# Second layer: router weights, softplus and the shared-expert stage rebalanced over ScalarE, VectorE and GpSimd

A Trainium2 kernel in raw Bass, reviewed for correctness before it was run.

## The reference

~~~python
import numpy as np
import jax
import jax.numpy as jnp
def _softmax(x, axis=-1):
    return jax.nn.softmax(x, axis=axis)
def _gelu(x):
    return jax.nn.gelu(x, approximate=True)
def _silu(x):
    return jax.nn.silu(x)
def _sigmoid(x):
    return jax.nn.sigmoid(x)
def _layernorm(x, axis=-1, eps=1e-05):
    m = jnp.mean(x, axis=axis, keepdims=True)
    v = jnp.var(x, axis=axis, keepdims=True)
    return (x - m) / jnp.sqrt(v + eps)
def _scatter_add(tgt, idx, src, axis=0):
    return tgt.at[idx].add(src)
def _segment_sum(src, seg, n):
    return jax.ops.segment_sum(src, seg, n)
kernel_name = 'mk_prb_d2_jaxref_r8_6e8930'
def setup_inputs(seed: int=0):
    np.random.seed(seed)
    _w = jnp.asarray
    def _L0_attn_setup():
        import jax, jax.numpy as jnp
        import numpy as np
        from jax import lax
        B, S, D = (4, 512, 128)
        EPS = 1e-06
        def gate_loop_operator(k, v, q, a):
            def binary_operator(e_i, e_j):
                a_i, kv_i = e_i
                a_j, kv_j = e_j
                return (a_j * a_i, a_j * kv_i + kv_j)
            kv = (k * v).astype(jnp.complex64)
            _, y = lax.associative_scan(binary_operator, (a, kv), axis=1)
            return q * jnp.real(y)
        key = jax.random.key(seed)
        ks = jax.random.split(key, 8)
        std = 0.01
        return {'x': jax.random.normal(ks[0], (B, S, D), dtype=jnp.float32), 'wq': jax.random.normal(ks[1], (D, D), dtype=jnp.float32) * std, 'wk': jax.random.normal(ks[2], (D, D), dtype=jnp.float32) * std, 'wv': jax.random.normal(ks[3], (D, D), dtype=jnp.float32) * std, 'wa': jax.random.normal(ks[4], (D, 2 * D), dtype=jnp.float32) * std, 'wg': jax.random.normal(ks[5], (D, D), dtype=jnp.float32) * std, 'wo': jax.random.normal(ks[6], (D, D), dtype=jnp.float32) * std, 'rms_scale': jnp.ones((D,), dtype=jnp.float32)}
    _L0_attn_in = _L0_attn_setup()
    def _L0_ffn_setup():
        import jax, jax.numpy as jnp
        import numpy as np
        TOP_K = 2
        key = jax.random.key(seed)
        k1, k2, k3, k4 = jax.random.split(key, 4)
        B, S, H, F, E = (2, 256, 128, 352, 8)
        hidden_states = jax.random.normal(k1, (B, S, H), dtype=jnp.float32)
        wqkv = jax.random.normal(k2, (3 * E, H), dtype=jnp.float32) * 0.02
        w1 = jax.random.normal(k3, (E, 2 * F, H), dtype=jnp.float32) * 0.02
        w2 = jax.random.normal(k4, (E, H, F), dtype=jnp.float32) * 0.02
        return {'hidden_states': hidden_states, 'wqkv': wqkv, 'w1': w1, 'w2': w2}
    _L0_ffn_in = _L0_ffn_setup()
    def _L1_attn_setup():
        import jax, jax.numpy as jnp
        import numpy as np
        B, T, H, N = (4, 256, 128, 16)
        DT_MIN, DT_MAX = (0.001, 0.1)
        A_INIT_MIN, A_INIT_MAX = (0.5, 2.0)
        def _inv_softplus(x):
            return x + jnp.log(-jnp.expm1(-x))
        def _reference_tuple_inner(x, A_log, B_mat, C_mat, D_vec, W_dt, b_dt):
            u = x
            A = -jnp.exp(A_log)
            dt = jax.nn.softplus(jnp.einsum('bth,gh->btg', u, W_dt) + b_dt)
            state0 = jnp.zeros((u.shape[0], A_log.shape[0], A_log.shape[1]), dtype=u.dtype)
            def step(state, inp):
                dt_t, u_t = inp
                dtA = dt_t[..., None]
                A_bar = jnp.exp(dtA * A)
                state = A_bar * state + dtA * B_mat * u_t[..., None]
                y_t = jnp.einsum('bhn,hn->bh', state, C_mat) + D_vec * u_t
                return (state, y_t)
            state_final, ys = jax.lax.scan(step, state0, (dt.transpose(1, 0, 2), u.transpose(1, 0, 2)))
            out = ys.transpose(1, 0, 2)
            return (out, state_final)
        key = jax.random.key(seed)
        kx, ka, kb, kc, kw, kdt = jax.random.split(key, 6)
        x = jax.random.normal(kx, (B, T, H), dtype=jnp.float32)
        A_log = jax.random.uniform(ka, (H, N), minval=np.log(A_INIT_MIN), maxval=np.log(A_INIT_MAX), dtype=jnp.float32)
        B_mat = 0.02 * jax.random.normal(kb, (H, N), dtype=jnp.float32)
        C_mat = 0.02 * jax.random.normal(kc, (H, N), dtype=jnp.float32)
        D_vec = jnp.ones((H,), dtype=jnp.float32)
        W_dt = 0.02 * jax.random.normal(kw, (H, H), dtype=jnp.float32)
        b_dt = _inv_softplus(jax.random.uniform(kdt, (H,), minval=DT_MIN, maxval=DT_MAX, dtype=jnp.float32))
        return {'x': x, 'A_log': A_log, 'B_mat': B_mat, 'C_mat': C_mat, 'D_vec': D_vec, 'W_dt': W_dt, 'b_dt': b_dt}
    _L1_attn_in = _L1_attn_setup()
    def _L1_ffn_setup():
        import jax, jax.numpy as jnp
        import numpy as np
        B, S, D = (4, 64, 128)
        E, K, H = (64, 8, 32)
        ES, HS = (2, 256)
        key = jax.random.key(seed)
        ks = jax.random.split(key, 8)
        scale = 0.02
        rn = lambda k, shape, s: jax.random.normal(k, shape, jnp.float32) * s
        return {'x': rn(ks[0], (B, S, D), 1.0), 'router_w': rn(ks[1], (D, E), scale), 'router_b': jnp.zeros((E,), jnp.float32), 'w1': rn(ks[2], (E, D, H), scale), 'b1': jnp.zeros((E, H), jnp.float32), 'w2': rn(ks[3], (E, H, D), scale), 'b2': jnp.zeros((E, D), jnp.float32), 'sw1': rn(ks[4], (ES, D, HS), scale), 'sb1': jnp.zeros((ES, HS), jnp.float32), 'sw2': rn(ks[5], (ES, HS, D), scale), 'sb2': jnp.zeros((ES, D), jnp.float32)}
    _L1_ffn_in = _L1_ffn_setup()
    _d = {'L0_attn_x': _L0_attn_in['x'], 'L0_attn_wq': _L0_attn_in['wq'], 'L0_attn_wk': _L0_attn_in['wk'], 'L0_attn_wv': _L0_attn_in['wv'], 'L0_attn_wa': _L0_attn_in['wa'], 'L0_attn_wg': _L0_attn_in['wg'], 'L0_attn_wo': _L0_attn_in['wo'], 'L0_attn_rms_scale': _L0_attn_in['rms_scale'], 'L0_ffn_wqkv': _L0_ffn_in['wqkv'], 'L0_ffn_w1': _L0_ffn_in['w1'], 'L0_ffn_w2': _L0_ffn_in['w2'], 'L1_attn_A_log': _L1_attn_in['A_log'], 'L1_attn_B_mat': _L1_attn_in['B_mat'], 'L1_attn_C_mat': _L1_attn_in['C_mat'], 'L1_attn_D_vec': _L1_attn_in['D_vec'], 'L1_attn_W_dt': _L1_attn_in['W_dt'], 'L1_attn_b_dt': _L1_attn_in['b_dt'], 'L1_ffn_router_w': _L1_ffn_in['router_w'], 'L1_ffn_router_b': _L1_ffn_in['router_b'], 'L1_ffn_w1': _L1_ffn_in['w1'], 'L1_ffn_b1': _L1_ffn_in['b1'], 'L1_ffn_w2': _L1_ffn_in['w2'], 'L1_ffn_b2': _L1_ffn_in['b2'], 'L1_ffn_sw1': _L1_ffn_in['sw1'], 'L1_ffn_sb1': _L1_ffn_in['sb1'], 'L1_ffn_sw2': _L1_ffn_in['sw2'], 'L1_ffn_sb2': _L1_ffn_in['sb2']}
    _x0 = _d['L0_attn_x']
    _d['L0_attn_x'] = jax.random.normal(jax.random.fold_in(jax.random.key(seed), 1), (4, 512, 128), dtype=_x0.dtype)
    del _x0
    return _d
def reference(L0_attn_x, L0_attn_wq, L0_attn_wk, L0_attn_wv, L0_attn_wa, L0_attn_wg, L0_attn_wo, L0_attn_rms_scale, L0_ffn_wqkv, L0_ffn_w1, L0_ffn_w2, L1_attn_A_log, L1_attn_B_mat, L1_attn_C_mat, L1_attn_D_vec, L1_attn_W_dt, L1_attn_b_dt, L1_ffn_router_w, L1_ffn_router_b, L1_ffn_w1, L1_ffn_b1, L1_ffn_w2, L1_ffn_b2, L1_ffn_sw1, L1_ffn_sb1, L1_ffn_sw2, L1_ffn_sb2):
    def _L0_attn_ref(x, wq, wk, wv, wa, wg, wo, rms_scale):
        import jax, jax.numpy as jnp
        import numpy as np
        from jax import lax
        B, S, D = (4, 512, 128)
        EPS = 1e-06
        def gate_loop_operator(k, v, q, a):
            def binary_operator(e_i, e_j):
                a_i, kv_i = e_i
                a_j, kv_j = e_j
                return (a_j * a_i, a_j * kv_i + kv_j)
            kv = (k * v).astype(jnp.complex64)
            _, y = lax.associative_scan(binary_operator, (a, kv), axis=1)
            return q * jnp.real(y)
        xn = x * lax.rsqrt(jnp.mean(x * x, axis=-1, keepdims=True) + EPS) * rms_scale
        q = xn @ wq
        k = xn @ wk
        v = xn @ wv
        a = xn @ wa
        g = xn @ wg
        a_r, a_i = jnp.split(a, 2, axis=-1)
        a_c = lax.complex(a_r, a_i)
        magnitude = jax.nn.sigmoid(jnp.abs(a_c))
        phase = jnp.angle(a_c)
        a_c = magnitude * jnp.exp(1j * phase)
        y = gate_loop_operator(k, v, q, a_c)
        y = y * jax.nn.silu(g)
        return y @ wo
    def _L0_ffn_ref(hidden_states, wqkv, w1, w2):
        import jax, jax.numpy as jnp
        import numpy as np
        TOP_K = 2
        b, s, h = hidden_states.shape
        E = w1.shape[0]
        mixed = hidden_states @ wqkv.T
        q, k, v = jnp.split(mixed, 3, axis=-1)
        q = q.astype(jnp.float32)
        k = k.astype(jnp.float32)
        v = v.astype(jnp.float32)
        attn = jax.nn.softmax(q[..., :, None] * k[..., None, :], axis=-1)
        logits = jnp.einsum('bsej,bsj->bse', attn, v).reshape(-1, E)
        top_logits, idx = jax.lax.top_k(logits, TOP_K)
        scores = jax.nn.softmax(top_logits.astype(jnp.float32), axis=-1).astype(hidden_states.dtype)
        N = b * s
        x = hidden_states.reshape(N, h)
        token_ids = jnp.repeat(jnp.arange(N), TOP_K)
        expert_ids = idx.reshape(-1)
        x_rep = x[token_ids]
        out = jnp.zeros_like(x_rep)
        for e in range(E):
            h1 = x_rep @ w1[e].T
            a, g = jnp.split(h1, 2, axis=-1)
            he = jax.nn.silu(a) * g @ w2[e].T
            out = out + jnp.where((expert_ids == e)[:, None], he, jnp.zeros((), out.dtype))
        out = out * scores.reshape(-1, 1)
        combined = out.reshape(N, TOP_K, h).sum(axis=1)
        return combined.reshape(b, s, h)
    def _L1_attn_ref(x, A_log, B_mat, C_mat, D_vec, W_dt, b_dt):
        import jax, jax.numpy as jnp
        import numpy as np
        B, T, H, N = (4, 256, 128, 16)
        DT_MIN, DT_MAX = (0.001, 0.1)
        A_INIT_MIN, A_INIT_MAX = (0.5, 2.0)
        def _inv_softplus(x):
            return x + jnp.log(-jnp.expm1(-x))
        def _reference_tuple_inner(x, A_log, B_mat, C_mat, D_vec, W_dt, b_dt):
            u = x
            A = -jnp.exp(A_log)
            dt = jax.nn.softplus(jnp.einsum('bth,gh->btg', u, W_dt) + b_dt)
            state0 = jnp.zeros((u.shape[0], A_log.shape[0], A_log.shape[1]), dtype=u.dtype)
            def step(state, inp):
                dt_t, u_t = inp
                dtA = dt_t[..., None]
                A_bar = jnp.exp(dtA * A)
                state = A_bar * state + dtA * B_mat * u_t[..., None]
                y_t = jnp.einsum('bhn,hn->bh', state, C_mat) + D_vec * u_t
                return (state, y_t)
            state_final, ys = jax.lax.scan(step, state0, (dt.transpose(1, 0, 2), u.transpose(1, 0, 2)))
            out = ys.transpose(1, 0, 2)
            return (out, state_final)
        return _reference_tuple_inner(x, A_log, B_mat, C_mat, D_vec, W_dt, b_dt)[0]
    def _L1_ffn_ref(x, router_w, router_b, w1, b1, w2, b2, sw1, sb1, sw2, sb2):
        import jax, jax.numpy as jnp
        import numpy as np
        B, S, D = (4, 64, 128)
        E, K, H = (64, 8, 32)
        ES, HS = (2, 256)
        b_, s_, d_ = x.shape
        xf = x.reshape(-1, d_)
        probs = jax.nn.softmax(xf @ router_w + router_b, axis=-1)
        tw, ti = jax.lax.top_k(probs, K)
        tw = tw / jnp.sum(tw, axis=-1, keepdims=True)
        def body(acc, p):
            W1, B1, W2, B2, e = p
            h = jax.nn.silu(xf @ W1 + B1) @ W2 + B2
            cw = jnp.sum(jnp.where(ti == e, tw, 0.0), axis=-1)
            return (acc + cw[:, None] * h, None)
        routed, _ = jax.lax.scan(body, jnp.zeros_like(xf), (w1, b1, w2, b2, jnp.arange(w1.shape[0])))
        def shared_mlp(W1, B1, W2, B2):
            return jax.nn.silu(xf @ W1 + B1) @ W2 + B2
        shared = jnp.sum(jax.vmap(shared_mlp)(sw1, sb1, sw2, sb2), axis=0)
        return (routed + shared).reshape(b_, s_, d_)
    x = L0_attn_x
    xn = _layernorm(x, axis=-1)
    x = x + _L0_attn_ref(xn, L0_attn_wq, L0_attn_wk, L0_attn_wv, L0_attn_wa, L0_attn_wg, L0_attn_wo, L0_attn_rms_scale) + _L0_ffn_ref(xn, L0_ffn_wqkv, L0_ffn_w1, L0_ffn_w2)
    xn = _layernorm(x, axis=-1)
    x = x + _L1_attn_ref(xn, L1_attn_A_log, L1_attn_B_mat, L1_attn_C_mat, L1_attn_D_vec, L1_attn_W_dt, L1_attn_b_dt) + _L1_ffn_ref(xn, L1_ffn_router_w, L1_ffn_router_b, L1_ffn_w1, L1_ffn_b1, L1_ffn_w2, L1_ffn_b2, L1_ffn_sw1, L1_ffn_sb1, L1_ffn_sw2, L1_ffn_sb2)
    return x
_drawn_inputs = setup_inputs
def setup_inputs(seed=0):
    import zlib
    import numpy as np
    out = dict(_drawn_inputs(seed))
    spreads = {'L0_attn_rms_scale': (1.0, 0.6),
     'L1_attn_D_vec': (1.0, 0.2),
     'L1_ffn_router_b': (0.0, 0.586),
     'L1_ffn_b1': (0.0, 0.8),
     'L1_ffn_b2': (0.0, 0.442),
     'L1_ffn_sb1': (0.0, 1.916),
     'L1_ffn_sb2': (0.0, 0.334)}
    factors = {'L0_attn_wq': 8.0,
     'L0_attn_wk': 8.0,
     'L0_attn_wv': 8.0,
     'L0_attn_wa': 8.0,
     'L0_attn_wg': 8.0,
     'L0_attn_wo': 8.0,
     'L0_ffn_wqkv': 8.0,
     'L0_ffn_w1': 8.0,
     'L0_ffn_w2': 8.0,
     'L1_attn_A_log': 8.0,
     'L1_attn_B_mat': 64.0,
     'L1_attn_C_mat': 64.0,
     'L1_attn_W_dt': 64.0,
     'L1_attn_b_dt': 64.0,
     'L1_ffn_router_w': 3.553,
     'L1_ffn_w1': 8.0,
     'L1_ffn_w2': 8.0,
     'L1_ffn_sw1': 5.927}
    for name, (base, spread) in spreads.items():
        noise = np.random.default_rng([zlib.crc32(name.encode()), seed]).standard_normal(out[name].shape)
        drawn = base * np.exp(spread * noise) if base else spread * noise
        out[name] = jnp.asarray(drawn.astype(out[name].dtype))
    for name, factor in factors.items():
        out[name] = (out[name] * factor).astype(out[name].dtype)
    return out
~~~

## The kernel before

This version passed the check below.

Parts that the change does not touch are left out, as marked.

~~~python
import math
from contextlib import ExitStack
import concourse.bass as bass
from concourse import mybir
ALU = mybir.AluOpType
ACT = mybir.ActivationFunctionType
AX = mybir.AxisListType.X
F32 = mybir.dt.float32
F32R = mybir.dt.float32r
BF16 = mybir.dt.bfloat16
P = 128
TB = 512
ROUND_TURN = 1.5 * 2.0 ** 10
ROUND_INT = 1.5 * 2.0 ** 23
V_RMS, V_D, V_BDT, V_SB2, V_SB1, V_B1 = 0, 1, 2, 3, 5, 9
N_VEC = 25
class Chain:
    def __init__(self, eng, sem, at=0):
        self.eng, self.sem, self.base, self.n = eng, sem, at, 0
    def __call__(self, ins):
        ins.then_inc(self.sem, 1)
        self.n += 1
# ... lines 23 to 25 left out
def program(nc, x, wq, wk, wv, wa, wg, wo, rms_scale, wqkv, w1, w2, A_log, B_mat, C_mat, D_vec, W_dt, b_dt,
            router_w, router_b, rw1, rb1, rw2, rb2, sw1, sb1, sw2, sb2, out):
    NB, T, D = x.shape
    NTOK = NB * T
    NT = NTOK // P
    TPB = TB // P
    E0, F2, _ = w1.shape
    F = F2 // 2
    FT = [(s, min(P, F - s)) for s in range(0, F, P)]
    NF = len(FT)
    E1, _, H1 = rw1.shape
    GE = P // H1
    NG = E1 // GE
    NS = A_log.shape[1]
    ES, _, HS = sw1.shape
    NSH = ES * HS // P
    LN_EPS, RMS_EPS = 1e-5, 1e-6
    TOPK = 2
# ... lines 44 to 48 left out
    with ExitStack() as ctx:
        def sb(name, shape, dt=F32):
            return ctx.enter_context(nc.sbuf_tensor(name, shape, dt))
        def sem(name):
            return ctx.enter_context(nc.semaphore(name))
# ... lines 54 to 91 left out
        qkv = sb("qkv", [P, NT, 3 * E0])
        pair = sb("pair", [P, NT, E0 * E0])
        pair2 = sb("pair2", [P, NT, E0 * E0])
        rsm = sb("rsm", [P, 4, NT, E0])
# ... lines 96 to 109 left out
        y_t = xn_tok[:].rearrange("p a b -> p (a b)")
        dt_t = sb("dt_t", [P, NTOK])
        win_t = sb("win_t", [P, NTOK])
        cw_b2 = sb("cw_b2", [E1, 2, TB])
# ... lines 114 to 119 left out
        psum = ctx.enter_context(nc.psum_tensor("psum", [P, 8, TB], F32))
# ... lines 121 to 127 left out
        out_done = sem("out_done")
        consts_ready = sem("consts_ready")
        var_ready, root_ready, rms_ready = sem("var_ready"), sem("root_ready"), sem("rms_ready")
        tok_ready = sem("tok_ready")
        small_turned, small_hi, small_copied = sem("small_turned"), sem("small_hi"), sem("small_copied")
        weights_split = sem("weights_split")
        turned, hi_ready, lo_ready = sem("turned"), sem("hi_ready"), sem("lo_ready")
        qkv_t_made, qkv_t_copied = sem("qkv_t_made"), sem("qkv_t_copied")
        qkv_made, qkv_copied = sem("qkv_made"), sem("qkv_copied")
        r0_arg, r0_exp = sem("r0_arg"), sem("r0_exp")
        e_turned, e_copied, e_split, w2_ready = sem("e_turned"), sem("e_copied"), sem("e_split"), sem("w2_ready")
        a_made, g_made, silu_done, gated = sem("a_made"), sem("g_made"), sem("silu_done"), sem("gated")
        o_made, o_added = sem("o_made"), sem("o_added")
        att_pe, att_act, att_dve, att_pool = sem("att_pe"), sem("att_act"), sem("att_dve"), sem("att_pool")
        dt_made, dt_left, sp_exp, sp_log = sem("dt_made"), sem("dt_left"), sem("sp_exp"), sem("sp_log")
        sp_poly, win_ready = sem("sp_poly"), sem("win_ready")
        lg_made, lg_biased = sem("lg_made"), sem("lg_biased")
        logits_made, r1_arg, r1_exp = sem("logits_made"), sem("r1_arg"), sem("r1_exp")
        cw_ready, cw_turned, cw_copied, cw_split = sem("cw_ready"), sem("cw_turned"), sem("cw_copied"), sem("cw_split")
        sh_made, sh_silu, sh_used, b2_used = sem("sh_made"), sem("sh_silu"), sem("sh_used"), sem("b2_used")
        g_split, h_made, cwx_made = sem("g_split"), sem("h_made"), sem("cwx_made")
        tanh_done, c1_done, hid_done, g_out = sem("tanh_done"), sem("c1_done"), sem("hid_done"), sem("g_out")
        decay_ready, scanned, weighted, y_added = sem("decay_ready"), sem("scanned"), sem("weighted"), sem("y_added")
        y_done, sum_ready, sum_turned, x2_ready = (
            sem("y_done"), sem("sum_ready"), sem("sum_turned"), sem("x2_ready"))
        def product(pe, acc, w_hi, w_lo, m_hi, m_lo):
            pe.matmul(acc, w_hi, m_hi, start=True, stop=False)
            pe.matmul(acc, w_lo, m_hi, start=False, stop=False)
            return pe.matmul(acc, w_hi, m_lo, start=False, stop=True)
        def blk(buf, b):
            return buf[:, b * TB:(b + 1) * TB]
        act_passed, pool_passed = sem("act_passed"), sem("pool_passed")
        NBLK = NB
        EPI = 2
        STEPS = EPI * NBLK * NF
        OUTS = EPI * NBLK
        N_ATT_PE, N_ATT_ACT, N_ATT_DVE, N_ATT_POOL = 7, 16, 25, 4
        CW_STEPS = (3, 4, 7, 8)
        GPI = 2
        GSTEPS = GPI * NBLK
        hid_ring = [hid[:, r, 0, :] for r in range(2)]
        c1_ring = [hid[:, r, 1, :] for r in range(2)]
        RING = 4
        decay_ring = [at[n] for n in ("k", "kv", "m2", "mag")]
        state_ring = [at[n] for n in ("ar", "ai", "decay", "theta")]
        term_ring = [at[n] for n in ("sq", "neg", "q", "s0")]
        softplus_bufs = [[at[n] for n in names] for names in (
            ("s0", "s1", "q"), ("m2", "decay", "mag"), ("k", "kv", "ar"), ("ai", "neg", "sq"))]
        A = {n: a[:, :] for n, a in at.items()}
        qkv_t = hid[:, :, :, :].rearrange("p a b t -> p (a b t)")[0:3 * E0, :]
        block = ctx.enter_context(nc.Block())
        @block.sync
        def _(sp):
            def load_expert(e, j):
                for half in range(2):
                    r0 = half * F
                    sp.dma_start(e_raw1[j][:, half * NF:half * NF + 2, :],
                                 w1[e, r0:r0 + 2 * P, :].rearrange("... (c p) d -> ... p c d", p=P)
                                 ).then_inc(e_in[j], 16)
                    sp.dma_start(e_raw1[j][0:FT[2][1], half * NF + 2, :],
                                 w1[e, r0 + 2 * P:r0 + F, :]).then_inc(e_in[j], 16)
                sp.dma_start(e_raw2[j][:, :], w2[e, :, :]).then_inc(e_in[j], 16)
            def load_group(g, j):
                load_group_w1(g, j)
                load_group_w2(g, j)
            def load_group_w1(g, j):
                sp.dma_start(g_raw1[j][:, :, :], rw1[bass.ds(g * GE, GE), :, :].rearrange("e d h -> d e h")
                             ).then_inc(g_in[j], 16)
            def load_group_w2(g, j):
                sp.dma_start(g_w2[j][:, :], rw2[bass.ds(g * GE, GE), :, :].rearrange("e h d -> (e h) d")
                             ).then_inc(g_w2_in[j], 16)
            for b in range(NB):
                sp.dma_start(res[:, b * TPB:(b + 1) * TPB, :], x_v[:, b * TPB:(b + 1) * TPB, :]).then_inc(x_in[b], 16)
            sp.dma_start(turn_raw[0:3 * E0, 0, :], wqkv).then_inc(turn_in, 16)
            sp.dma_start(turn_raw[:, 1, :], W_dt).then_inc(turn_in, 16)
# ... lines 203 to 210 left out
            load_expert(0, 0)
            for n, w in enumerate((wk, wv, None, None, wg, wq)):
                if w is not None:
                    sp.dma_start(proj_raw[:, n, :], w).then_inc(proj_in, 16)
            sp.dma_start(proj_raw[:, 2:4, :], wa.rearrange("d (c h) -> d c h", h=P)).then_inc(proj_in, 16)
# ... lines 216 to 243 left out
        def _(pool):
# ... lines 245 to 284 left out
            for j in range(GPI):
                pool.wait_ge(g_in[j], 16)
                split_group(j)
            n0 = own.n
            def turn(i, last):
                nonlocal own
                own = Chain(pool, pool_own, i * 3 * EPI + n0)
                def attend(out, a, b, op):
                    pool.nop().then_inc(pool_passed, 1)
                    pool.tensor_tensor(out, a, b, op).then_inc(att_pool, 1)
                def dve_step(n):
                    pool.wait_ge(att_dve, i * N_ATT_DVE + 1 + n)
                def next_expert(j):
                    pool.wait_ge(e_copied, i * 2 * EPI + 2 * EPI + 2 * j + 1)
                    pool.wait_ge(g_made, i * STEPS + (j + 1) * NBLK * NF)
                    pool.nop().then_inc(pool_passed, 1)
                    expert_w1(j)
                    pool.wait_ge(e_copied, i * 2 * EPI + 2 * EPI + 2 * j + 2)
                    pool.wait_ge(o_made, i * OUTS + (j + 1) * NBLK + 2)
                    pool.nop().then_inc(pool_passed, 1)
                    expert_w2(j)
                pool.wait_ge(att_act, i * N_ATT_ACT + 1 + 9)
                attend(A["q"], A["q"], A["sq"], ALU.mult)
                dve_step(12)
                attend(A["ai"], A["theta"], A["ar"], ALU.subtract)
                if not last:
                    next_expert(0)
                dve_step(18)
                attend(A["mag"], A["kv"], A["neg"], ALU.mult)
                dve_step(20)
                attend(A["ai"], A["ai"], A["neg"], ALU.mult)
                if not last:
                    next_expert(1)
            with pool.Fori(0, NB - 1) as i:
                turn(i, False)
            turn(NB - 1, True)
            own = Chain(pool, pool_own, n0 + (NB - 1) * 3 * EPI)
            for b in range(NBLK):
                pool.wait_ge(sp_exp, b + 1)
                e, _, p = softplus_bufs[b]
                own(pool.tensor_scalar(p[:, :], e[:, :], -1.0 / 4, 1.0 / 3, ALU.mult, ALU.add))
                own(pool.tensor_tensor(p[:, :], p[:, :], e[:, :], ALU.mult))
                own(pool.tensor_scalar(p[:, :], p[:, :], 1.0, -1.0 / 2, ALU.mult, ALU.add))
                own(pool.tensor_tensor(p[:, :], p[:, :], e[:, :], ALU.mult))
                own(pool.tensor_scalar(p[:, :], p[:, :], 1.0, 1.0, ALU.mult, ALU.add))
                own(pool.tensor_tensor(p[:, :], p[:, :], e[:, :], ALU.mult))
                pool.nop().then_inc(sp_poly, 1)
            pool.wait_ge(cw_turned, NBLK)
            own(pool.tensor_scalar(y_t, u_t, vec_t[:, V_D:V_D + 1], 0.0, ALU.mult, ALU.add))
            n0 = own.base + own.n
            def group_turn(i, last):
                own = Chain(pool, pool_own, i * (GSTEPS + 3 * GPI) + n0)
                for s in range(GSTEPS):
                    j, tb = divmod(s, NBLK)
                    pool.wait_ge(weighted, i * GSTEPS + s + 1 + RING)
                    pool.nop().then_inc(pool_passed, 1)
                    own(pool.tensor_tensor(blk(y_t, tb), blk(y_t, tb), term_ring[s % RING][:, :], ALU.add))
                    pool.nop().then_inc(y_added, 1)
                    if s % NBLK == NBLK - 1 and not last:
                        pool.wait_ge(g_in[j], i * 16 + 32)
                        pool.wait_ge(cwx_made, i * GSTEPS + (j + 1) * NBLK)
                        own_split(own, i, j)
            def own_split(own, i, j):
                src = g_raw1[j][:, :, :].rearrange("p e h -> p (e h)")
                pool.nop().then_inc(pool_passed, 1)
                own(pool.tensor_scalar(g_hi[j][:, :], src, 1.0, 0.0, ALU.mult, ALU.add))
                own(pool.tensor_tensor(g_lo[j][:, :], src, g_hi[j][:, :].bitcast(F32), ALU.subtract))
                own(pool.tensor_copy(sel_now[j][:, :], sel[:, bass.ds((i * GPI + GPI + j) * P, P)]))
                pool.nop().then_inc(g_split, 1)
            pool.nop().then_inc(y_added, RING)
            with pool.Fori(0, NG // GPI - 1) as i:
                group_turn(i, False)
            group_turn(NG // GPI - 1, True)
            pool.nop().then_inc(y_done, 1)
        @block.scalar
        def _(act):
# ... lines 361 to 370 left out
            for b in range(NBLK):
                act.wait_ge(turned, b + 1)
                act.activation(blk(xn_hi, b), ps[b][:, :], ACT.Copy).then_inc(hi_ready, 1)
            def copy_w1(j, before):
                act.wait_ge(e_turned, before + 1)
# ... lines 376 to 384 left out
            for b in range(NBLK):
                act.wait_ge(qkv_t_made, b + 1)
                act.activation(blk(qkv_t, b), ps[b][0:3 * E0, :], ACT.Copy).then_inc(qkv_t_copied, 1)
            act.nop().then_inc(silu_done, 2)
            act.nop().then_inc(att_act, 1)
            copy_w1(0, 0)
            copy_w2(0, 0, 4)
            act.wait_ge(r0_arg, 1)
            act.activation(pair[:, :, :], pair[:, :, :], ACT.Exp).then_inc(r0_exp, 1)
            act.wait_ge(rms_ready, 1)
            act.wait_ge(tok_ready, NT)
            for t in range(NT):
                act.activation(xr_tok[:, t, :], xn_tok[:, t, :], ACT.Copy, scale=nrm[:, 5, t:t + 1]
                               ).then_inc(tok_ready, 1)
            copy_w1(1, 2)
            copy_w2(1, 2, 5)
            for b in range(NBLK):
                act.wait_ge(turned, NBLK + b + 1)
                act.activation(blk(xr_hi, b), ps[4 + b][:, :], ACT.Identity,
                               scale=vec_t[:, V_RMS:V_RMS + 1]).then_inc(hi_ready, 1)
            act.wait_ge(r0_arg, 2)
            act.activation(rsm[:, 1, :, :], rsm[:, 1, :, :], ACT.Exp).then_inc(r0_exp, 1)
            act.wait_ge(late_in, 16 * 8)
            own(act.activation(ssm_a[:, :], ssm_raw[:, 0, :], ACT.Exp))
            own(act.activation(ssm_a[:, :], ssm_a[:, :], ACT.Copy, scale=-1.0))
            own(act.activation(b1_half[:, :], vec_t[:, V_B1:V_B1 + NG], ACT.Copy, scale=0.5))
            n0 = own.n
            def turn(i, last):
# ... lines 413 to 419 left out
                def attention(s):
# ... lines 421 to 427 left out
                    if s == 6:
                        pe_step(4)
                        att(act.activation(A["ai"], ps[7][:, :], ACT.Copy))
                        att(act.activation(A["m2"], A["ai"], ACT.Square))
                        att(act.activation(A["neg"], A["ar"], ACT.Abs))
                    if s == 8:
                        pe_step(5)
# ... lines 435 to 444 left out
                    if s == 17:
                        dve_step(17)
                        att(act.activation(A["m2"], A["theta"], ACT.Abs))
                        att(act.activation(A["mag"], A["theta"], ACT.Sin, scale=math.pi))
                        att(act.activation(A["k"], A["m2"], ACT.Sin, scale=-math.pi, bias=half_pi[:, 0:1]))
                        att(act.activation(A["theta"], A["mag"], ACT.Square))
                        att(act.activation(A["m2"], A["theta"], ACT.Copy, scale=-2.0, bias=1.0))
                for s in range(STEPS):
                    M = FT[s % NF][1]
                    act.wait_ge(a_made, i * STEPS + s + 1)
                    act.wait_ge(gated, i * STEPS + s + 1)
                    act.activation(sil[0:M, s % 2, :], ps[s % 2][0:M, :], ACT.Silu).then_inc(silu_done, 1)
                    attention(s)
                    if last:
                        continue
                    copied = (i + 1) * 2 * EPI
                    if s == 12:
                        act.wait_ge(e_split, i * EPI + 1)
                        copy_w1(0, copied)
                    if s == 15:
                        act.wait_ge(w2_ready, i * EPI + 1)
                        copy_w2(0, copied, 6)
                    if s == 18:
                        act.wait_ge(e_split, i * EPI + 2)
                        copy_w1(1, copied + 2)
                    if s == 21:
                        act.wait_ge(w2_ready, i * EPI + 2)
                        copy_w2(1, copied + 2, 7)
                assert att.n == N_ATT_ACT
            with act.Fori(0, NB - 1) as i:
                turn(i, False)
            turn(NB - 1, True)
            own = Chain(act, act_own, n0 + (NB - 1) * 3 * EPI)
            act.activation(warm[:, 0:1], half_pi[:, :], ACT.Sqrt)
            act.wait_ge(var_ready, 3)
            act.activation(nrm[:, 1, :], nrm[:, 0, :], ACT.Sqrt).then_inc(root_ready, 1)
            act.activation(warm[:, 1:2], half_pi[:, :], ACT.Exp)
            for b in range(NBLK):
                act.wait_ge(turned, 2 * NBLK + b + 1)
                own(act.activation(blk(u_t, b), ps[b][:, :], ACT.Copy))
                act.activation(blk(xn_hi, b), blk(u_t, b), ACT.Copy).then_inc(hi_ready, 1)
            for b in range(NBLK):
                act.wait_ge(dt_made, b + 1)
                own(act.activation(blk(dt_t, b), ps[4 + b][:, :], ACT.Identity, bias=vec_t[:, V_BDT:V_BDT + 1]))
                act.nop().then_inc(dt_left, 1)
            for b in range(NBLK):
                e = softplus_bufs[b][0]
                own(act.activation(e[:, :], blk(dt_t, b), ACT.Abs))
                own(act.activation(e[:, :], e[:, :], ACT.Exp, scale=-1.0))
                act.nop().then_inc(sp_exp, 1)
            act.wait_ge(r1_arg, 1)
            act.activation(pair[:, :, :], pair[:, :, :], ACT.Exp).then_inc(r1_exp, 1)
            for b in range(NBLK):
                e, l, _ = softplus_bufs[b]
                act.activation(l[:, :], e[:, :], ACT.Ln, bias=1.0).then_inc(sp_log, 1)
            def copy_cw(b):
                act.wait_ge(cw_turned, b + 1)
                if b >= 2:
                    act.wait_ge(b2_used, b - 1)
                act.activation(cw_b2[:, b % 2, :], ps[b % 2][0:E1, :], ACT.Copy, scale=2.0).then_inc(cw_copied, 1)
            for c in range(NSH * NBLK):
                k, tb = divmod(c, NBLK)
                for b, at_step in enumerate(CW_STEPS):
                    if c == at_step:
                        copy_cw(b)
                act.wait_ge(sh_made, c + 1)
                if c >= 2:
                    act.wait_ge(sh_used, c - 1)
                act.activation(hid[:, c % 2, 2, :], ps[2 + c % 2][:, :], ACT.Silu,
                               bias=vec_t[:, V_SB1 + k:V_SB1 + k + 1]).then_inc(sh_silu, 1)
            act.activation(warm[:, 2:3], half_pi[:, :], ACT.Exp)
            act.nop().then_inc(tanh_done, 2)
            act.nop().then_inc(weighted, RING)
            def decay(i, s):
                act.wait_ge(scanned, i * GSTEPS + s + 1)
                act.nop().then_inc(act_passed, 1)
                act.activation(decay_ring[s % RING][:, :], blk(dt_t, s % NBLK), ACT.Exp,
                               scale=ssm_a[:, bass.ds(i * GPI + s // NBLK, 1)]).then_inc(decay_ready, 1)
            def group_turn(i, last):
                for s in range(GSTEPS):
                    g = i * GPI + s // NBLK
                    act.wait_ge(h_made, i * GSTEPS + s + 1)
                    act.wait_ge(c1_done, i * GSTEPS + s + 1)
                    act.nop().then_inc(act_passed, 1)
                    act.activation(sil[:, s % 2, :], ps[s % 2][:, :], ACT.Tanh, scale=0.5,
                                   bias=b1_half[:, bass.ds(g, 1)]).then_inc(tanh_done, 1)
                    if s + 2 < GSTEPS:
                        decay(i, s + 2)
                    elif not last:
                        decay(i + 1, s + 2 - GSTEPS)
                    act.wait_ge(scanned, i * GSTEPS + s + 1 + RING)
                    act.wait_ge(y_added, i * GSTEPS + s + 1)
                    act.nop().then_inc(act_passed, 1)
                    act.activation(term_ring[s % RING][:, :], state_ring[s % RING][:, :], ACT.Copy,
                                   scale=ssm_cb[:, bass.ds(g, 1)]).then_inc(weighted, 1)
            act.wait_ge(win_ready, NBLK)
            for s in range(2):
                decay(0, s)
            with act.Fori(0, NG // GPI - 1) as i:
                group_turn(i, False)
            group_turn(NG // GPI - 1, True)
        @block.vector
        def _(dve):
            own = Chain(dve, dve_own)
            def norm_stats(layer, done=0):
# ... lines 550 to 558 left out
                own.wait()
                own(dve.tensor_scalar(nrm[:, 0, :], mv[:, :, 1], LN_EPS, None, ALU.add))
                dve.nop().then_inc(var_ready, 1)
            norm_stats(0)
# ... lines 563 to 565 left out
            own(dve.tensor_tensor(nrm[:, 3, :], nrm[:, 3, :], nrm[:, 2, :], ALU.mult))
            own(dve.tensor_scalar(nrm[:, 3, :], nrm[:, 3, :], RMS_EPS, None, ALU.add))
            dve.nop().then_inc(var_ready, 1)
            for t in range(NT):
# ... lines 570 to 579 left out
            for b in range(NBLK):
                dve.wait_ge(hi_ready, b + 1)
                dve.tensor_tensor(blk(xn_lo, b), ps[b][:, :], blk(xn_hi, b).bitcast(F32), ALU.subtract
                                  ).then_inc(lo_ready, 1)
            dve.wait_ge(qkv_made, 1)
# ... lines 585 to 588 left out
            def over_e(a):
                return a[:, :, :, None].to_broadcast([P, NT, E0, E0])
            def over_j(a):
                return a[:, :, None, :].to_broadcast([P, NT, E0, E0])
            pr = pair[:, :, :].rearrange("p t (e j) -> p t e j", j=E0)
            pr2 = pair2[:, :, :].rearrange("p t (e j) -> p t e j", j=E0)
            q, k, v = (qkv[:, :, n * E0:(n + 1) * E0] for n in range(3))
# ... lines 596 to 622 left out
            for b in range(NBLK):
                dve.wait_ge(hi_ready, NBLK + b + 1)
                dve.scalar_tensor_tensor(blk(xr_lo, b), ps[4 + b][:, :], vec_t[:, V_RMS:V_RMS + 1],
                                         blk(xr_hi, b).bitcast(F32), ALU.mult, ALU.subtract).then_inc(lo_ready, 1)
            dve.wait_ge(r0_exp, 2)
            own(dve.tensor_tensor(ex, ex, chosen, ALU.mult))
            own(dve.tensor_reduce(rrow[:, 1, :], ex, AX, ALU.add))
            own(dve.reciprocal(rrow[:, 2, :], rrow[:, 1, :]))
            own(dve.tensor_tensor(score0[:, :, :], ex, rrow[:, 2, :, None].to_broadcast([P, NT, E0]), ALU.mult))
            dve.nop().then_inc(o_added, 2)
            def gate(i, s):
                tb, ft = divmod(s % (NBLK * NF), NF)
                M = FT[ft][1]
# ... lines 636 to 745 left out
            for b in range(NBLK):
                dve.wait_ge(hi_ready, 2 * NBLK + b + 1)
                dve.tensor_tensor(blk(xn_lo, b), blk(u_t, b), blk(xn_hi, b).bitcast(F32), ALU.subtract
                                  ).then_inc(lo_ready, 1)
            dve.wait_ge(late_in, 16 * 8)
            top = rsm[:, 0, :, :]
            for b in range(NBLK):
                dve.wait_ge(lg_made, b + 1)
                if b >= 2:
                    dve.wait_ge(logits_made, b - 1)
                dve.tensor_scalar(cw_b2[:, b % 2, :], ps[b][0:E1, :], rbias[:, 0:1], None, ALU.add
                                  ).then_inc(lg_biased, 1)
            logits = psum[:, 0:2, :].rearrange("p b (t e) -> p (b t) e", e=E1)
            dve.wait_ge(logits_made, NBLK)
            for t in range(NT):
                dve.max(top[:, t, :], logits[:, t, :]).then_inc(dve_own, 1)
            own.n += NT
            own.wait()
            for t in range(NT):
                dve.match_replace(pair2[:, t, :], top[:, t, :], logits[:, t, :], -3.0e38).then_inc(dve_own, 1)
            own.n += NT
            own.wait()
            own(dve.tensor_tensor(pair2[:, :, :], logits, pair2[:, :, :], ALU.not_equal))
            own(dve.tensor_tensor(pair[:, :, :], logits, top[:, :, 0:1].to_broadcast([P, NT, E1]), ALU.subtract))
            dve.nop().then_inc(r1_arg, 1)
            dve.wait_ge(r1_exp, 1)
            own(dve.tensor_tensor(pair[:, :, :], pair[:, :, :], pair2[:, :, :], ALU.mult))
            own(dve.tensor_reduce(rrow[:, 0, :], pair[:, :, :], AX, ALU.add))
            own(dve.reciprocal(rrow[:, 1, :], rrow[:, 0, :]))
            own(dve.tensor_scalar(rrow[:, 1, :], rrow[:, 1, :], 0.5, None, ALU.mult))
            dve.wait_ge(turned, 3 * NBLK)
            for n in range(2):
                own(dve.tensor_tensor(xn_tok[:, :, n * E1:(n + 1) * E1], pair[:, :, :],
                                      rrow[:, 1, :, None].to_broadcast([P, NT, E1]), ALU.mult))
            dve.nop().then_inc(cw_ready, 1)
            def split_cw(b):
                dve.wait_ge(cw_turned, b + 1)
                dve.wait_ge(cw_copied, b + 1)
                own(dve.tensor_copy(blk(cw_hl, b), ps[b % 2][:, :]))
                low = cw_hl[E1:P, b * TB:(b + 1) * TB]
                own(dve.tensor_tensor(low, ps[b % 2][E1:P, :], low.bitcast(F32), ALU.subtract))
                dve.nop().then_inc(cw_split, 1)
            def softplus(b):
                e, l, p = softplus_bufs[b]
                mask = at["theta"]
                dve.wait_ge(sp_log, b + 1)
                dve.wait_ge(sp_poly, b + 1)
                own(dve.tensor_scalar(mask[:, :], e[:, :], 2.0 ** -6, None, ALU.is_lt))
                own(dve.copy_predicated(l[:, :], mask[:, :].bitcast(mybir.dt.uint32), p[:, :]))
                own(dve.scalar_tensor_tensor(blk(dt_t, b), blk(dt_t, b), 0.0, l[:, :], ALU.max, ALU.add))
                own(dve.tensor_tensor(blk(win_t, b), blk(dt_t, b), blk(u_t, b), ALU.mult))
                dve.nop().then_inc(win_ready, 1)
            for half in (0, 2):
                split_cw(half)
                split_cw(half + 1)
                softplus(half)
                softplus(half + 1)
            dve.nop().then_inc(c1_done, 2)
            dve.nop().then_inc(hid_done, 2)
            dve.nop().then_inc(scanned, RING)
            def scan(i, s):
                dve.wait_ge(decay_ready, i * GSTEPS + s + 1)
                dve.wait_ge(weighted, i * GSTEPS + s + 1)
                dve.tensor_tensor_scan(state_ring[s % RING][:, :], decay_ring[s % RING][:, :],
                                       blk(win_t, s % NBLK), 0.0, ALU.mult, ALU.add).then_inc(scanned, 1)
            def group_turn(i, last):
                for s in range(GSTEPS):
                    g = i * GPI + s // NBLK
                    c = i * GSTEPS + s
                    dve.wait_ge(tanh_done, c + 3)
                    dve.wait_ge(cwx_made, c + 1)
                    dve.wait_ge(hid_done, c + 1)
                    dve.scalar_tensor_tensor(c1_ring[s % 2], sil[:, s % 2, :], 1.0, ps[2 + s % 2][:, :],
                                             ALU.add, ALU.mult).then_inc(c1_done, 1)
                    if s + 1 < GSTEPS:
                        scan(i, s + 1)
                    elif not last:
                        scan(i + 1, 0)
                    dve.wait_ge(c1_done, c + 3)
                    dve.wait_ge(g_out, c + 1)
                    dve.scalar_tensor_tensor(hid_ring[s % 2], ps[s % 2][:, :], vec_t[:, bass.ds(g + V_B1, 1)],
                                             c1_ring[s % 2], ALU.add, ALU.mult).then_inc(hid_done, 1)
            scan(0, 0)
            with dve.Fori(0, NG // GPI - 1) as i:
                group_turn(i, False)
            group_turn(NG // GPI - 1, True)
            dve.wait_ge(g_out, NG * NBLK + 2)
            dve.wait_ge(y_done, 1)
            for b in range(NBLK):
                own(dve.scalar_tensor_tensor(blk(y_t, b), ps[4 + b][:, :], sb2_sum[:, 0:1], blk(y_t, b),
                                             ALU.add, ALU.add))
                dve.nop().then_inc(sum_ready, 1)
            for b in range(NBLK):
                dve.wait_ge(sum_turned, b + 1)
                r = res[:, b * TPB:(b + 1) * TPB, :].rearrange("p t d -> p (t d)")
                dve.tensor_tensor(r, r, ps[b][:, :], ALU.add).then_inc(x2_ready, 1)
        @block.tensor
        def _(pe):
# ... lines 844 to 855 left out
            def turn_w1(j, loads):
                pe.wait_ge(e_in[j], loads)
                for half in range(2):
                    for n, (f0, m) in enumerate(FT):
                        ins = pe.transpose(ps[6 + half][:, f0:f0 + m], e_raw1[j][0:m, half * NF + n, :],
                                           ident[0:m, 0:m])
                ins.then_inc(e_turned, 1)
# ... lines 863 to 868 left out
            for b in range(NBLK):
                pe.wait_ge(hi_ready, b + 1)
                pe.wait_ge(lo_ready, b + 1)
                product(pe, ps[b][0:3 * E0, :], turn_hi[:, 0, 0:3 * E0], turn_lo[:, 0, 0:3 * E0],
                        blk(xn_hi, b), blk(xn_lo, b)).then_inc(qkv_t_made, 1)
            for t in range(NT):
                pe.wait_ge(qkv_t_copied, t // TPB + 1)
# ... lines 876 to 885 left out
            def hidden(i, s):
# ... lines 887 to 892 left out
                product(pe, ps[s % 2][0:m, :], e_hi[j][:, f0:f0 + m], e_lo[j][:, f0:f0 + m],
                        blk(xn_hi, tb), blk(xn_lo, tb)).then_inc(a_made, 1)
                pe.wait_ge(gated, i * STEPS + s + 1)
                product(pe, ps[2 + s % 2][0:m, :], e_hi[j][:, F + f0:F + f0 + m], e_lo[j][:, F + f0:F + f0 + m],
                        blk(xn_hi, tb), blk(xn_lo, tb)).then_inc(g_made, 1)
            def output(i, o, tiles):
                j, tb = divmod(o, NBLK)
# ... lines 900 to 960 left out
            AHEAD = 2
# ... lines 962 to 985 left out
            for b in range(NBLK):
                pe.wait_ge(hi_ready, 2 * NBLK + b + 1)
                pe.wait_ge(lo_ready, 2 * NBLK + b + 1)
                product(pe, ps[b][0:E1, :], rout_hi[:, :], rout_lo[:, :], blk(xn_hi, b), blk(xn_lo, b)
                        ).then_inc(lg_made, 1)
                product(pe, ps[4 + b][:, :], turn_hi[:, 1, :], turn_lo[:, 1, :], blk(xn_hi, b), blk(xn_lo, b)
                        ).then_inc(dt_made, 1)
            for b in range(NBLK):
# ... lines 994 to 999 left out
            def shared_in(c):
# ... lines 1001 to 1004 left out
                product(pe, ps[2 + c % 2][:, :], sw1_hi[:, e, n * P:(n + 1) * P], sw1_lo[:, e, n * P:(n + 1) * P],
                        blk(xn_hi, tb), blk(xn_lo, tb)).then_inc(sh_made, 1)
            def shared_out(c):
                k, tb = divmod(c, NBLK)
# ... lines 1009 to 1013 left out
            def turn_cw(b):
                pe.wait_ge(cw_ready, 1)
                if b >= 2:
                    pe.wait_ge(cw_copied, b - 1)
                    pe.wait_ge(cw_split, b - 1)
                for n in range(TPB):
                    ins = pe.transpose(ps[b % 2][:, n * P:(n + 1) * P], xn_tok[:, b * TPB + n, :], ident[:, :])
                ins.then_inc(cw_turned, 1)
            def second_biases(b):
                pe.wait_ge(cw_copied, b + 1)
                pe.matmul(ps[4 + b][:, :], b2_sb[:, :], cw_b2[:, b % 2, :], start=False, stop=False,
                          skip_group_check=True).then_inc(b2_used, 1)
            shared_in(0)
            for c in range(NSH * NBLK):
                for b, at_step in enumerate(CW_STEPS):
                    if c == at_step:
                        turn_cw(b)
                if c + 1 < NSH * NBLK:
                    shared_in(c + 1)
                shared_out(c)
                for b, at_step in enumerate(CW_STEPS):
                    if c == max(at_step, NBLK) + 1 + b % 2:
                        second_biases(b)
            pe.wait_ge(cw_split, NBLK)
            def expert_in(i, s):
                j, tb = divmod(s, NBLK)
                if tb == 0:
                    pe.wait_ge(g_split, i * GPI + j + 1)
                pe.wait_ge(hid_done, i * GSTEPS + s + 1)
                product(pe, ps[s % 2][:, :], g_hi[j][:, :], g_lo[j][:, :], blk(xn_hi, tb), blk(xn_lo, tb)
                        ).then_inc(h_made, 1)
                pe.wait_ge(c1_done, i * GSTEPS + s + 1)
                pe.matmul(ps[2 + s % 2][:, :], sel_now[j][:, :], blk(cw_hl, tb), start=True, stop=True
                          ).then_inc(cwx_made, 1)
            def expert_out(i, s, last):
                j, tb = divmod(s, NBLK)
                if tb == 0:
                    pe.wait_ge(g_w2_in[j], i * 16 + 16)
                pe.wait_ge(hid_done, i * GSTEPS + s + 3)
                pe.matmul(ps[4 + tb][:, :], g_w2[j][:, :], hid_ring[s % 2], start=False,
                          stop=last and j == GPI - 1, skip_group_check=True).then_inc(g_out, 1)
# ... lines 1055 to 1073 left out
_INS = ['L0_attn_x', 'L0_attn_wq', 'L0_attn_wk', 'L0_attn_wv', 'L0_attn_wa', 'L0_attn_wg', 'L0_attn_wo',
# ... lines 1075 to 1078 left out
def kernel(**inputs):
# ... lines 1080 to 1085 left out
    for name in _INS:
        a = _np.ascontiguousarray(inputs[name])
        arrays[f"in_{name}"] = a
        args.append(nc.dram_tensor(f"in_{name}", a.shape, _mybir.dt.from_np(a.dtype), kind="ExternalInput").ap())
    x = arrays["in_L0_attn_x"]
    args.append(nc.dram_tensor("out_0", x.shape, _mybir.dt.from_np(x.dtype), kind="ExternalOutput").ap())
# ... lines 1092 to 1095 left out
~~~

## The change

The change lets ScalarE start the shared-expert Silus earlier by moving the router Exp and the softplus Abs/Exp/Ln to step `c == NBLK` of the shared loop. The small-argument log polynomial, previously all on GpSimd, is divided: GpSimd keeps blocks 0 and 1 (`POOL_LOGS = 2`), and VectorE does blocks 2 and 3 in fused `scalar_tensor_tensor` steps. The combine-weight turn now goes first to VectorE's split and then to ScalarE's copy, and `CW_STEPS` becomes `(4, 4, 7, 8)` to match the new timing.

~~~diff
--- before.py
+++ after.py
@@ -161,9 +161,10 @@
         EPI = 2
         STEPS = EPI * NBLK * NF
         OUTS = EPI * NBLK
         N_ATT_PE, N_ATT_ACT, N_ATT_DVE, N_ATT_POOL = 7, 16, 25, 4
-        CW_STEPS = (3, 4, 7, 8)
+        CW_STEPS = (4, 4, 7, 8)
+        POOL_LOGS = 2
         GPI = 2
         GSTEPS = GPI * NBLK
         hid_ring = [hid[:, r, 0, :] for r in range(2)]
         c1_ring = [hid[:, r, 1, :] for r in range(2)]
@@ -318,9 +319,9 @@
             with pool.Fori(0, NB - 1) as i:
                 turn(i, False)
             turn(NB - 1, True)
             own = Chain(pool, pool_own, n0 + (NB - 1) * 3 * EPI)
-            for b in range(NBLK):
+            for b in range(POOL_LOGS):
                 pool.wait_ge(sp_exp, b + 1)
                 e, _, p = softplus_bufs[b]
                 own(pool.tensor_scalar(p[:, :], e[:, :], -1.0 / 4, 1.0 / 3, ALU.mult, ALU.add))
                 own(pool.tensor_tensor(p[:, :], p[:, :], e[:, :], ALU.mult))
@@ -486,25 +487,26 @@
             for b in range(NBLK):
                 act.wait_ge(dt_made, b + 1)
                 own(act.activation(blk(dt_t, b), ps[4 + b][:, :], ACT.Identity, bias=vec_t[:, V_BDT:V_BDT + 1]))
                 act.nop().then_inc(dt_left, 1)
-            for b in range(NBLK):
-                e = softplus_bufs[b][0]
-                own(act.activation(e[:, :], blk(dt_t, b), ACT.Abs))
-                own(act.activation(e[:, :], e[:, :], ACT.Exp, scale=-1.0))
-                act.nop().then_inc(sp_exp, 1)
-            act.wait_ge(r1_arg, 1)
-            act.activation(pair[:, :, :], pair[:, :, :], ACT.Exp).then_inc(r1_exp, 1)
-            for b in range(NBLK):
-                e, l, _ = softplus_bufs[b]
-                act.activation(l[:, :], e[:, :], ACT.Ln, bias=1.0).then_inc(sp_log, 1)
             def copy_cw(b):
-                act.wait_ge(cw_turned, b + 1)
+                act.wait_ge(cw_split, b + 1)
                 if b >= 2:
                     act.wait_ge(b2_used, b - 1)
                 act.activation(cw_b2[:, b % 2, :], ps[b % 2][0:E1, :], ACT.Copy, scale=2.0).then_inc(cw_copied, 1)
             for c in range(NSH * NBLK):
                 k, tb = divmod(c, NBLK)
+                if c == NBLK:
+                    act.wait_ge(r1_arg, 1)
+                    act.activation(pair[:, :, :], pair[:, :, :], ACT.Exp).then_inc(r1_exp, 1)
+                    for b in range(NBLK):
+                        e = softplus_bufs[b][0]
+                        own(act.activation(e[:, :], blk(dt_t, b), ACT.Abs))
+                        own(act.activation(e[:, :], e[:, :], ACT.Exp, scale=-1.0))
+                        act.nop().then_inc(sp_exp, 1)
+                    for b in range(NBLK):
+                        e, l, _ = softplus_bufs[b]
+                        act.activation(l[:, :], e[:, :], ACT.Ln, bias=1.0).then_inc(sp_log, 1)
                 for b, at_step in enumerate(CW_STEPS):
                     if c == at_step:
                         copy_cw(b)
                 act.wait_ge(sh_made, c + 1)
@@ -779,31 +781,37 @@
                                       rrow[:, 1, :, None].to_broadcast([P, NT, E1]), ALU.mult))
             dve.nop().then_inc(cw_ready, 1)
             def split_cw(b):
                 dve.wait_ge(cw_turned, b + 1)
-                dve.wait_ge(cw_copied, b + 1)
                 own(dve.tensor_copy(blk(cw_hl, b), ps[b % 2][:, :]))
                 low = cw_hl[E1:P, b * TB:(b + 1) * TB]
                 own(dve.tensor_tensor(low, ps[b % 2][E1:P, :], low.bitcast(F32), ALU.subtract))
                 dve.nop().then_inc(cw_split, 1)
             def softplus(b):
                 e, l, p = softplus_bufs[b]
                 mask = at["theta"]
                 dve.wait_ge(sp_log, b + 1)
-                dve.wait_ge(sp_poly, b + 1)
+                if b < POOL_LOGS:
+                    dve.wait_ge(sp_poly, b + 1)
                 own(dve.tensor_scalar(mask[:, :], e[:, :], 2.0 ** -6, None, ALU.is_lt))
                 own(dve.copy_predicated(l[:, :], mask[:, :].bitcast(mybir.dt.uint32), p[:, :]))
                 own(dve.scalar_tensor_tensor(blk(dt_t, b), blk(dt_t, b), 0.0, l[:, :], ALU.max, ALU.add))
                 own(dve.tensor_tensor(blk(win_t, b), blk(dt_t, b), blk(u_t, b), ALU.mult))
                 dve.nop().then_inc(win_ready, 1)
+            split_cw(0)
+            split_cw(1)
+            for b in range(POOL_LOGS, NBLK):
+                e, _, p = softplus_bufs[b]
+                dve.wait_ge(sp_exp, b + 1)
+                own(dve.tensor_scalar(p[:, :], e[:, :], -1.0 / 4, None, ALU.mult))
+                for c in (1.0 / 3, -1.0 / 2, 1.0):
+                    own(dve.scalar_tensor_tensor(p[:, :], p[:, :], c, e[:, :], ALU.add, ALU.mult))
             for half in (0, 2):
-                split_cw(half)
-                split_cw(half + 1)
+                if half:
+                    split_cw(2)
+                    split_cw(3)
                 softplus(half)
                 softplus(half + 1)
-            dve.nop().then_inc(c1_done, 2)
-            dve.nop().then_inc(hid_done, 2)
-            dve.nop().then_inc(scanned, RING)
             def scan(i, s):
                 dve.wait_ge(decay_ready, i * GSTEPS + s + 1)
                 dve.wait_ge(weighted, i * GSTEPS + s + 1)
                 dve.tensor_tensor_scan(state_ring[s % RING][:, :], decay_ring[s % RING][:, :],
~~~

## The check

The check is the build for the chip, then a run in the instruction-level simulator with its race detector on. The run must end, and the outputs must be finite and agree with the reference within bounds. The ways it can end:

A. it passes
B. a data race: two accesses to the same memory (SBUF, PSUM or DRAM) that nothing orders, a PSUM bank conflict among them
C. a semaphore race: a wait that different increments can meet, or an increment or clear that is not ordered with a wait and can change what the wait sees
D. deadlock or hang: instructions wait on each other for ever, whether the build finds the cycle, the simulator stops, or the run times out
E. NaN or inf turns up in an output or on the way
F. wrong values: finite, but they differ from the reference by more than the check allows
G. a read of memory that was never written or still holds another tile's data, or an access out of bounds
H. the build refuses the kernel: no space, an operand or instruction that the hardware rules do not allow, or a check of the builder such as low-precision accumulation
I. the chip stops the program with an error

## The review, before the run

**Routed-expert and scan hand-over (least trust).** The diff removes three VectorE lines: `dve.nop().then_inc(c1_done, 2)`, `dve.nop().then_inc(hid_done, 2)` and `dve.nop().then_inc(scanned, RING)`. No added line puts them back, and the hunk's counts (31 old lines, 37 new) agree with that.

The unchanged waits still count on them:
- After a Tanh, VectorE waits `tanh_done >= c + 3`, and ScalarE still gives `tanh_done` its 2.
- PE's `expert_out` waits `hid_done >= s + 3` for the result of step s, which is 2 plus s+1.
- ScalarE waits `scanned >= s + 1 + RING` for scan s, which is 4 plus s+1.

The total given in advance was therefore exactly 2, 2 and 4. A second source in the omitted lines would have made the old waits pass too early. All three semaphores now start the group stage at 0.

Trace of the first trip:
- ScalarE passes `win_ready >= 4` and enters `decay(0, 0)`. That waits `scanned >= 1`.
- `scanned` rises only in `scan`. VectorE's `scan(0, 0)` first waits `decay_ready >= 1`, which only `decay` raises. This is a cycle of two engines.
- PE in `expert_in(0, 0)` waits `hid_done >= 1`. Only VectorE's group loop raises it, and that loop itself waits `hid_done >= c + 1` = 1 before its first increment. VectorE would block on itself even if the scan cycle were gone.
- `c1_done` has the same shape: Tanh 0 needs `c1_done >= 1`, and the c1 operation needs `tanh_done >= 3`, which is that Tanh.
- GpSimd waits `weighted >= 1 + RING` = 5, with only the advance 4 present.

ScalarE, VectorE, PE and GpSimd all stop, so `out` is never completed.

**Does anything fail earlier?** The shared stage has 4·4 = 16 steps.

- **PE against ScalarE before c = 4.** ScalarE steps 0–3 need only `sh_made` and `sh_used`, which PE supplies without `cw_ready`. PE then waits for `cw_ready` in `turn_cw(0)`. ScalarE at c = 4 waits `r1_arg`, which depends only on earlier logits. No cycle.
- **Banks 0/1, blocks 0 and 1.** VectorE finishes reading the logits before `cw_ready`. PE turns both blocks at c = 4, VectorE splits them on `cw_turned`, and ScalarE copies them on `cw_split >= b + 1`. VectorE and ScalarE reads of one bank are ordered, now in the opposite sense.
- **Blocks 2 and 3.** `turn_cw(2)` and `turn_cw(3)` wait `cw_copied >= 1, 2` and `cw_split >= 1, 2`, both reached from c = 4. `copy_cw(2)` and `copy_cw(3)` wait `b2_used >= 1, 2`, given by `second_biases` at c = 5 and 6. The other two fall at c = 8 and 10.
- **Expert matmuls over the last copy.** `cw_split >= 4` no longer implies the copy, but PE has already waited `cw_copied >= 4` in `second_biases(3)`.
- **Softplus buffers.** VectorE writes `p` of blocks 2/3 (`ar`, `sq`) after `sp_exp >= 3, 4`, long after the last attention use. ScalarE's Ln only reads `e` meanwhile and writes a different buffer.
- **`sp_poly`.** GpSimd gives 2, and VectorE waits only for 1 and 2. VectorE's own polynomial is in its `own` chain.
- **Polynomial.** −e/4, then (p+1/3)e, (p−1/2)e, (p+1)e equals e − e²/2 + e³/3 − e⁴/4, as on GpSimd.
- **`y_t` over `xn_tok`.** GpSimd still waits `cw_turned >= NBLK`.
- **`cw_b2`.** ScalarE's write follows VectorE's `logits_made >= NBLK` through `cw_ready`, `cw_turned` and `cw_split`.
- **Build.** The operand shapes and instruction forms are ones the file already uses. No new storage is claimed.

The rebalancing itself holds up, so the run should reach the group stage cleanly and stop there.

A 2%, B 1%, C 1%, D 94%, E 0.5%, F 0.5%, G 0.3%, H 0.5%, I 0.2%.
Forecast: D.

## The result

The version deadlocked.

~~~text
DeadlockException: Deadlock detected!
simulate(): machine quiescent with 21 timeline(s) still parked — deadlock:
  core 0 I-1224: parked on SemWait { wait: SyncWait { sync_type: semaphore, id: 176, ant_name: Some("scanned"), wait_mode: sem_ge_imm, wait_value: Some(1), wait_reg: None }, receive_overhead_ns: 4 }
  core 0 I-197: parked on SemWait { wait: SyncWait { sync_type: semaphore, id: 174, ant_name: Some("g_out"), wait_mode: sem_ge_reg, wait_value: None, wait_reg: Some("SP_tmp_194") }, receive_overhead_ns: 0 }
  core 0 I-2639: parked on SemWait { wait: SyncWait { sync_type: semaphore, id: 175, ant_name: Some("decay_ready"), wait_mode: sem_ge_imm, wait_value: Some(1), wait_reg: None }, receive_overhead_ns: 11 }
  core 0 I-4114: parked on DeviceAcquire { device: Engine { engine: PE, component: WAIT_STAGE }, role: OTHER, parts: DeviceParts { mask: 65535, mode: 0 } }
  core 0 I-4114: parked on SemWait { wait: SyncWait { sync_type: semaphore, id: 173, ant_name: Some("hid_done"), wait_mode: sem_ge_imm, wait_value: Some(1), wait_reg: None }, receive_overhead_ns: 29 }
  core 0 I-4115: parked on DeviceAcquire { device: Engine { engine: PE, component: WAIT_STAGE }, role: OTHER, parts: DeviceParts { mask: 65535, mode: 0 } }
  core 0 I-4116: parked on DeviceAcquire { device: Engine { engine: PE, component: WAIT_STAGE }, role: OTHER, parts: DeviceParts { mask: 65535, mode: 0 } }
  core 0 I-4118: parked on DeviceAcquire { device: Engine { engine: PE, component: WAIT_STAGE }, role: OTHER, parts: DeviceParts { mask: 65535, mode: 0 } }
  core 0 I-4120: parked on DeviceAcquire { device: Engine { engine: PE, component: WAIT_STAGE }, role: OTHER, parts: DeviceParts { mask: 65535, mode: 0 } }
  core 0 I-4121: parked on DeviceAcquire { device: Engine { engine: PE, component: WAIT_STAGE }, role: OTHER, parts: DeviceParts { mask: 65535, mode: 0 } }
  core 0 I-4122: parked on DeviceAcquire { device: Engine { engine: PE, component: WAIT_STAGE }, role: OTHER, parts: DeviceParts { mask: 65535, mode: 0 } }
  core 0 I-4124: parked on DeviceAcquire { device: Engine { engine: PE, component: WAIT_STAGE }, role: OTHER, parts: DeviceParts { mask: 65535, mode: 0 } }
  core 0 I-446: parked on SemWait { wait: SyncWait { sync_type: semaphore, id: 177, ant_name: Some("weighted"), wait_mode: sem_ge_reg, wait_value: None, wait_reg: Some("Pool_tmp_443") }, receive_overhead_ns: 8 }
  Core 0: DVE waits for ACT, ACT waits for DVE.
  The program has branches, so an instruction said to be still to come may never run.
[cut]
~~~

## The repair

A later version passed the same check. Against the failing version:

~~~diff
--- before.py
+++ after.py
@@ -805,18 +805,21 @@
                 own(dve.tensor_scalar(p[:, :], e[:, :], -1.0 / 4, None, ALU.mult))
                 for c in (1.0 / 3, -1.0 / 2, 1.0):
                     own(dve.scalar_tensor_tensor(p[:, :], p[:, :], c, e[:, :], ALU.add, ALU.mult))
             for half in (0, 2):
                 if half:
                     split_cw(2)
                     split_cw(3)
                 softplus(half)
                 softplus(half + 1)
+            dve.nop().then_inc(c1_done, 2)
+            dve.nop().then_inc(hid_done, 2)
+            dve.nop().then_inc(scanned, RING)
             def scan(i, s):
                 dve.wait_ge(decay_ready, i * GSTEPS + s + 1)
                 dve.wait_ge(weighted, i * GSTEPS + s + 1)
                 dve.tensor_tensor_scan(state_ring[s % RING][:, :], decay_ring[s % RING][:, :],
                                        blk(win_t, s % NBLK), 0.0, ALU.mult, ALU.add).then_inc(scanned, 1)
             def group_turn(i, last):
                 for s in range(GSTEPS):
                     g = i * GPI + s // NBLK
                     c = i * GSTEPS + s
~~~

## Why

**The fault.** The change takes three lines off VectorE's stream, after the last `softplus` call, and puts them back nowhere:

- `dve.nop().then_inc(c1_done, 2)`
- `dve.nop().then_inc(hid_done, 2)`
- `dve.nop().then_inc(scanned, RING)`

They are the starting credits of the routed-expert and scan rings. The unchanged waits still count them. With the credit of 4, `act.wait_ge(scanned, i * GSTEPS + s + 1)` in `decay` means that scan s−4, the last reader of that `decay_ring` slot, is done. Without it, the same wait asks for scan s itself.

**Code order at the stop.**

- VectorE raises `win_ready` four times, then enters `scan(0, 0)`. There `dve.wait_ge(decay_ready, ...)`, here ≥ 1, comes first. The scan with `.then_inc(scanned, 1)` comes after it.
- ScalarE passes `act.wait_ge(win_ready, NBLK)`, then enters `decay(0, 0)`. There the wait `scanned` ≥ 1 comes first. The Exp with `.then_inc(decay_ready, 1)` comes after it.

So ScalarE waits for an increment that stands behind VectorE's wait, and VectorE waits for one that stands behind ScalarE's. Both semaphores are at 0. The message shows I-1224 parked on `scanned` at 1 and I-2639 on `decay_ready` at 1, and says "DVE waits for ACT, ACT waits for DVE."

**The other parked lines.**

- I-4114 waits for `hid_done` at 1, as `expert_in(0, 0)` on PE does. Its first increment is in VectorE's `group_turn`, after `scan(0, 0)`. The `DeviceAcquire` lines all name PE's wait stage and fit work held at that wait (I-4114 itself) or queued behind it.
- I-446 waits for `weighted` by a register. On the first trip the code asks for 1 + RING = 5, and only ScalarE's advance of 4 has been given.
- I-197 waits for `g_out`, which in the printed lines is raised only in PE's `expert_out`; VectorE's last wait, `NG * NBLK + 2`, points to an advance of 2 in lines left out. The SP line that waits is left out above.

**The repair.** It puts back the same three lines at the same place, before `scan`. No wait is lowered or dropped, so this is a cure: the increments that the waits count exist again.

By the code each line is needed, though no run restores only some of them:

- Without the `scanned` line, the cycle above stands.
- Without the `hid_done` line, PE's `expert_in(0, 0)` waits for `hid_done` ≥ 1, and that increment lies behind VectorE's `tanh_done` wait. Tanh 0 needs `h_made` ≥ 1 from that same PE step. VectorE's own `dve.wait_ge(hid_done, c + 1)` also precedes its first increment.
- Without the `c1_done` line, Tanh 0 waits for `c1_done` ≥ 1, while the operation that raises it waits for `tanh_done` ≥ 3, which is 2 in advance plus Tanh 0.

**What has nothing to do with it.** `CW_STEPS`, `POOL_LOGS`, the move of the Exp and softplus work to `c == NBLK`, the wait of `copy_cw` on `cw_split`, and VectorE's polynomial are not changed by the repair diff, and the later version passed.

**Not settled.** The tool's list is cut: 13 of the 21 parked timelines are printed. The `hid_done` and `c1_done` cycles through VectorE are read from the code; in the failing run VectorE stopped before them, at `scan(0, 0)`. Whether the credits could stand earlier in VectorE's stream is not run.

## On a chip

It would very probably hang a chip too, until the execution timeout: by the code, each engine's wait needs an increment that the other issues only after its own wait. The Trainium skill, "Debugging Trainium Hangs", lists unsatisfiable semaphore waits among the usual causes of kernel-level hangs. This was not run on a chip.

## The review in hindsight

The review was right in letter, cause and place. The deciding step was to treat the three removed lines as part of the arithmetic of waits that had not changed: "The total given in advance was therefore exactly 2, 2 and 4." From `hid_done >= s + 3` in `expert_out` and `scanned >= s + 1 + RING`, it found what those two semaphores had to start with; the matching wait for `c1_done`, `dve.wait_ge(c1_done, c + 3)`, is not in its list. It had already checked that no added line puts the increments back.

It then traced the first trip and named the pair that the simulator printed: `decay(0, 0)` waiting for `scanned >= 1` and `scan(0, 0)` waiting for `decay_ready >= 1`. It also predicted PE's wait for `hid_done >= 1` and GpSimd's wait on `weighted`. SyncE's wait on `g_out` was not listed, but that is only a consequence.

It also looked for an earlier stop in the rebalanced shared-expert stage and found none. The stop came just after that stage, and the repair left the rebalancing as it was, which bears this out.

## What to carry to other kernels

When a change moves or rewrites a block that ends in bare increments, match every removed `nop().then_inc(...)` with an added one or with a change to the waits that count it. Such an increment may be the starting credit of a ring, and the waits that need it can stand on other engines, in lines that the diff does not touch. For each semaphore in a ring, put the first trip's numbers in: if the semaphore starts at 0, the first wait asks for 1 and every increment stands behind that wait, directly or through another engine's wait that needs it passed first, the ring does not start.
